# A change to a kernel

A Trainium2 kernel in raw Bass. Each change is traced through the code before it is run; then its result is given, and at the end why.

## The inputs

The reference program's inputs, by name, type and shape:

~~~text
x: float32 [12500, 256]
src: int32 [200000]
dst: int32 [200000]
L0_gnn_W: float32 [256, 256]
L0_gnn_att_src: float32 [4, 64]
L0_gnn_att_dst: float32 [4, 64]
L0_gnn_bias: float32 [256]
L0_gnn_ln_gamma: float32 [256]
L0_gnn_ln_beta: float32 [256]
L0_mix_w_norm1: float32 [256]
L0_mix_w_qkv: float32 [256, 768]
L0_mix_w_out: float32 [256, 256]
L0_mix_b_out: float32 [256]
L0_mix_w_norm2: float32 [256]
L0_ffn_gamma: float32 [256]
L0_ffn_beta: float32 [256]
L0_ffn_Wr: float32 [256, 8]
L0_ffn_br: float32 [8]
L0_ffn_W1: float32 [8, 256, 512]
L0_ffn_b1: float32 [8, 512]
L0_ffn_W2: float32 [8, 512, 256]
L0_ffn_b2: float32 [8, 256]
~~~

## The kernel

This version passes the check below. Parts that the changes do not touch are left out, as marked.

~~~python
from contextlib import ExitStack, contextmanager
import concourse.bass as bass
from concourse import mybir
P = 128
N = 12500
D = 256
E = 200000
TILES = (N + P - 1) // P
TAIL = N - (TILES - 1) * P
NP = TILES * P
GH = 4
GF = D // GH
MH = 8
MF = D // MH
C = D // P
SUM = D + GH
ROW = D + 2 * GH
WIDE = D + 4 * GH
G = 4
SPAN = G * P
SUPERS = -(-E // SPAN)
RING = 6
TURN = RING * G
TURNS = -(-SUPERS // RING)
# ... lines 25 to 32 stand in the diff
SPAN_BITS = SPAN.bit_length() - 1
assert all(x * INVERSE >> INVERSE_BITS == x // RING for x in range(SUPERS))
assert PAIRS % PAIR_RING == 0 and PAIRS <= 512 and SUPERS <= 512
EPART = 125
ECOL = E // EPART
NO_NODE = (1 << 15) - 1
SPREAD = 50.0
FAR = 1e30
EXPERTS = 8
# ... lines 42 to 49 left out
I32 = mybir.dt.int32
# ... lines 51 to 59 left out
def allocate(nc, ctx):
    def sb(name, shape, dt=F32):
        return ctx.enter_context(nc.sbuf_tensor(name, shape, dt))
# ... lines 63 to 65 left out
    s.src_table = nc.dram_tensor("src_table", [P * COLS, 1], I32).ap()
    s.dst_row = nc.dram_tensor("dst_row", [P * COLS, 1], I16).ap()
    s.src_placed = nc.dram_tensor("src_placed", [P * COLS, 1], I32).ap()
# ... lines 69 to 73 left out
    s.big = sb("big", [P, TILES * SUM])
    s.x_tiles = s.big[:, 0:(TILES + 1) * D].rearrange("p (t d) -> p t d", d=D)
    s.sums = s.big[:, :].rearrange("p (t d) -> p t d", d=SUM)
# ... lines 77 to 90 left out
    before = nc.snapshot_sems()
# ... lines 92 to 109 left out
def from_item(eng, sem, n, first, value):
    if not isinstance(n, int) or n >= first:
        eng.wait_ge(sem, value)
def fixed(eng, value):
    return value if isinstance(value, int) else eng.snap(value)
# ... lines 115 to 124 left out
def project(nc, s, x, src_table, dst_row, dst, W, att_src, att_dst, w_norm1, w_qkv):
    with ExitStack() as ctx:
        def sb(name, shape, dt=F32):
            return ctx.enter_context(nc.sbuf_tensor(name, shape, dt))
        def psum(name, shape):
            return ctx.enter_context(nc.psum_tensor(name, shape, F32))
# ... lines 131 to 155 left out
        probe = sb("probe", [P, 1], I32)
        found = sb("found", [P, 1], I32)
# ... lines 158 to 169 left out
        w_ready = sem("a_w_ready")
# ... lines 171 to 204 left out
        with nc.Block() as block:
# ... lines 206 to 231 left out
            def _(g):
# ... lines 233 to 248 left out
                g.tensor_scalar(s.valid[:, :], node_id[:, :], float(N), None, ALU.is_lt).then_inc(consts, 1)
# ... lines 250 to 253 left out
                while step:
                    g.tensor_scalar(cand[:, :], pos[:, :], float(step), None, ALU.add).then_inc(pool_step, 1)
                    g.wait_ge(pool_step, n + 1)
                    g.tensor_scalar(probe[:, :], cand[:, :], float(E), -1.0, ALU.min, ALU.add).then_inc(pool_step, 1)
                    g.tensor_scalar(inside[:, :], cand[:, :], float(E), float(step), ALU.is_le, ALU.mult).then_inc(pool_step, 1)
# ... lines 259 to 272 left out
            def _(v):
# ... lines 274 to 279 left out
                for c in range(C):
                    for a in range(2):
                        first = D + 2 * GH * a
                        v.tensor_reduce(w_ext[:, c, first:first + GH],
                                        att_w[:, 2 * c + a, :].rearrange("p (h f) -> p h f", h=GH), AX.X, ALU.add).then_inc(w_ready, 1)
                v.wait_ge(w_ready, 2 * C)
                for c in range(C):
                    for a in range(2):
                        first = D + 2 * GH * a
                        v.tensor_scalar(w_ext[:, c, first + GH:first + 2 * GH], w_ext[:, c, first:first + GH], 0.2, None,
                                        ALU.mult).then_inc(w_ready, 1)
                for c in range(C):
                    v.tensor_scalar(wq[:, c, :], wq[:, c, :], wn[:, c:c + 1], None, ALU.mult).then_inc(w_ready, 1)
# ... lines 293 to 356 left out
            def _(act):
# ... lines 358 to 361 left out
                def copy_rT(t, u):
                    act.wait_ge(rT_psum, t + 1)
                    act.activation(rT[:, u, :, :], ps_t[:, u, 0:D].rearrange("p (c n) -> p c n", c=C), ACT.Copy).then_inc(rT_ready, 1)
                copy_rT(0, 0)
                with act.Fori(0, TILES - 1, 2) as t0:
                    for u in range(2):
                        t = t0 + u
                        act.wait_ge(k_min, t + 1)
                        act.activation(values[:, u, :], ps_kv[:, u, D:2 * D], ACT.Copy).then_inc(v_ready, 1)
                        act.activation(k_exp[:, u, :], k_exp[:, u, :], ACT.Exp).then_inc(k_expd, 1)
                        act.wait_ge(q_min, t + 1)
                        act.activation(q_exp[:, u, :], q_exp[:, u, :], ACT.Exp).then_inc(q_expd, 1)
                        copy_rT(t + 1, 1 - u)
            @block.tensor
            def _(pe):
                pe.wait_ge(consts, 9)
                pe.wait_ge(w_ready, 5 * C)
                def transpose_r(t, u):
                    pe.wait_ge(r_ready, t + 1)
                    for c in range(C):
                        mm = pe.transpose(ps_t[:, u, c * P:(c + 1) * P], r[:, u, c * P:(c + 1) * P], s.ident[:, :])
                    mm.then_inc(rT_psum, 1)
# ... lines 384 to 389 left out
                with pe.Fori(0, TILES - 1, 2) as t0:
                    for u in range(2):
# ... lines 392 to 394 left out
                        for c in range(C):
                            mm = pe.matmul(ps_kv[:, u, :], rT[:, u, c, :], wq[:, c, D:3 * D], start=(c == 0), stop=(c == C - 1))
                        mm.then_inc(kv_psum, 1)
                        pe.wait_ge(q_free, t + 1)
                        for m in range(C):
                            for c in range(C):
                                mm = pe.matmul(ps_q[:, u, m * P:(m + 1) * P], wq[:, c, m * P:(m + 1) * P], rT[:, u, c, :],
                                               start=(c == 0), stop=(c == C - 1))
                        mm.then_inc(q_psum, 1)
                        pe.wait_ge(h_free, t + 1)
                        for c in range(C):
                            mm = pe.matmul(ps_h[:, 0:WIDE], rT[:, u, c, :], w_ext[:, c, :], start=(c == 0), stop=(c == C - 1))
                        mm.then_inc(h_psum, 1)
# ... lines 408 to 417 left out
def check_inputs(nc, s, dst):
    with ExitStack() as ctx:
        def sb(name, shape, dt=F32):
            return ctx.enter_context(nc.sbuf_tensor(name, shape, dt))
        here = sb("i_here", [P, ECOL], I32)
        behind = sb("i_behind", [P, ECOL], I32)
# ... lines 424 to 431 left out
        with nc.Block() as block:
            @block.sync
            def _(sp):
                rows = EPART - 1
                sp.dma_start(here[0:EPART, :], dst.rearrange("(p c) -> p c", p=EPART)).then_inc(dst_in, 16)
# ... lines 437 to 444 left out
            def _(v):
# ... lines 446 to 452 left out
                v.tensor_tensor(here[0:EPART, :], here[0:EPART, :], behind[0:EPART, :], ALU.subtract).then_inc(step, 1)
                v.wait_ge(step, 2)
                v.wait_ge(signs_ready, 1)
                v.tensor_reduce(signs[0:EPART, 0:1], here[0:EPART, :], AX.X, ALU.max).then_inc(signs_ready, 1)
# ... lines 457 to 463 left out
def faulty(eng, s, k):
    return eng.value_load(s.fault[0:1, k:k + 1], min_val=0, max_val=1)
def sort_by_window(nc, s, dst_table):
    with ExitStack() as ctx:
        def sb(name, shape, dt=F32):
            return ctx.enter_context(nc.sbuf_tensor(name, shape, dt))
        def sem(name):
            return nc.alloc_semaphore(name=name)
        every_src = sb("j_every_src", [P, COLS], I32)
        every_dst = sb("j_every_dst", [P, COLS], I32)
        window_i = sb("j_window_i", [P, COLS], I32)
        window = sb("j_window", [P, COLS])
        before = sb("j_before", [P, P])
        hot = sb("j_hot", [P, P])
# ... lines 478 to 485 left out
        entry = sb("j_entry", [P, 1])
        pos_i = sb("j_pos_i", [P, 1], I32)
        col_i = sb("j_col_i", [P, 1], I32)
        entry_i = sb("j_entry_i", [P, 1], I32)
        src_now = sb("j_src_now", [P, 1], I32)
        dst_now = sb("j_dst_now", [P, 1], I16)
        ps_rank = ctx.enter_context(nc.psum_tensor("j_ps_rank", [P, 512], F32))
        ps_count = ctx.enter_context(nc.psum_tensor("j_ps_count", [P, 512], F32))
# ... lines 494 to 496 left out
        hot_ready = sem("j_hot_ready")
# ... lines 498 to 502 left out
        with nc.Block() as block:
# ... lines 504 to 529 left out
            def _(pe):
                with pe.If(faulty(pe, s, 0) != 0):
                    with pe.Fori(0, COLS) as c:
                        pe.wait_ge(hot_ready, c + 1)
                        pe.matmul(ps_count[:, 0:P], s.ones[:, :], hot[:, :], start=True, stop=True).then_inc(counted, 1)
                    pe.wait_ge(masked, 2)
                    with pe.Fori(0, COLS) as c:
                        pe.wait_ge(hot_ready, c + (COLS + 1))
                        pe.matmul(ps_count[:, 0:P], s.ones[:, :], hot[:, :], start=True, stop=True)
                        pe.matmul(ps_rank[:, 0:P], before[:, :], hot[:, :], start=True, stop=True).then_inc(counted, 1)
            @block.vector
            def _(v):
                with v.If(faulty(v, s, 0) != 0):
# ... lines 543 to 547 left out
                    v.tensor_scalar(window[:, :], window_i[:, :], float(P - 1), None, ALU.min).then_inc(step, 1)
                    v.wait_ge(step, 4)
                    def one_hot(c):
                        v.tensor_scalar(hot[:, :], s.row_iota[:, :], window[:, bass.ds(c, 1)], None, ALU.is_equal).then_inc(hot_ready, 1)
                    with v.Fori(0, COLS) as c:
                        one_hot(c)
# ... lines 554 to 566 left out
                    def place_chunk(c, u, turn, n):
                        one_hot(c)
                        from_item(v, scattered[1 - u], c, 1, turn * 32 + 32 * u)
# ... lines 570 to 574 left out
                        v.tensor_tensor(own[:, :], place[:, :], hot[:, :], ALU.mult).then_inc(step, 1)
# ... lines 576 to 585 left out
                        v.scalar_tensor_tensor(part[:, :], col[:, :], -float(P), pos[:, :], ALU.mult, ALU.add).then_inc(step, 1)
                        v.wait_ge(step, n + 8)
                        v.scalar_tensor_tensor(entry[:, :], part[:, :], float(COLS), col[:, :], ALU.mult, ALU.add).then_inc(step, 1)
                        v.wait_ge(step, n + 9)
                        v.wait_ge(placed_parts, c * 2 + 2)
                        v.tensor_copy(entry_i[:, :], entry[:, :]).then_inc(placed, 1)
# ... lines 592 to 596 left out
def plan_pairs(nc, s, plan):
    with ExitStack() as ctx:
        def sb(name, shape, dt=F32):
            return ctx.enter_context(nc.sbuf_tensor(name, shape, dt))
        def sem(name):
            return nc.alloc_semaphore(name=name)
        past_i = sb("past_i", [P, 1], I32)
# ... lines 604 to 606 left out
        after = sb("after", [P, PAIRS])
        crossed = sb("crossed", [P, SUPERS + 1])
        super_f = sb("super_f", [1, PAIRS])
        turn_i = sb("turn_i", [1, PAIRS], I32)
# ... lines 611 to 613 left out
        ps_window = ctx.enter_context(nc.psum_tensor("plan_ps_window", [P, 512], F32))
        ps_crossed = ctx.enter_context(nc.psum_tensor("plan_ps_crossed", [P, 512], F32))
# ... lines 616 to 619 left out
        tables = sem("b_tables")
# ... lines 621 to 623 left out
        with nc.Block() as block:
# ... lines 625 to 631 left out
            def _(pe):
                pe.wait_ge(masks, 2)
                pe.matmul(ps_window[:, 0:PAIRS], s.ones[0:WINDOWS, :], after[0:WINDOWS, :], start=True, stop=True)
                pe.matmul(ps_crossed[:, 0:SUPERS + 1], s.ones[0:WINDOWS, :], crossed[0:WINDOWS, :], start=True, stop=True).then_inc(counted, 1)
            @block.vector
            def _(v):
# ... lines 638 to 640 left out
                v.tensor_scalar(past_i[:, :], past_i[:, :], SPAN_BITS, None, ALU.arith_shift_right).then_inc(step, 1)
                v.wait_ge(step, 2)
                v.tensor_copy(past_super[:, :], past_i[:, :]).then_inc(step, 1)
                v.wait_ge(step, 3)
                v.tensor_tensor(end_pair[:, :], past_super[:, :], s.part_id[:, :], ALU.add).then_inc(step, 1)
                v.wait_ge(counts_set, 1)
                v.tensor_scalar(crossed[:, :], count[:, 0:SUPERS + 1], past_super[:, 0:1], None, ALU.is_gt).then_inc(masks, 1)
                v.wait_ge(step, 4)
                v.tensor_scalar(after[:, :], count[:, 0:PAIRS], end_pair[:, 0:1], None, ALU.is_gt).then_inc(masks, 1)
# ... lines 650 to 664 stand in the diff
                                peak_all[:, :].unsqueeze(1).to_broadcast([P, TILES, GH]), ALU.add).then_inc(shifted, 1)
                v.wait_ge(shifted, 2)
                v.scalar_tensor_tensor(s.shift[:, :, GH:2 * GH], sloped[:, :, :], 0.2, sloped[:, :, :],
                                       ALU.mult, ALU.max).then_inc(shifted, 1)
                v.memset(s.big[:, :], 0.0).then_inc(shifted, 1)
def shift_by_target(nc, s, plan):
    with ExitStack() as ctx:
        def sb(name, shape, dt=F32):
            return ctx.enter_context(nc.sbuf_tensor(name, shape, dt))
        def sem(name):
            return nc.alloc_semaphore(name=name)
        index = sb("l_index", [P, G], I32)
        targets = sb("l_targets", [P, SPAN], I16)
        rows = sb("l_rows", [P, G, ROW])
        away = sb("l_away", [P, G, P])
        wide = sb("l_wide", [P, G, GH, P])
        reach = sb("l_reach", [P, G, GH, P])
        best = sb("l_best", [P, GH, G])
        best_of = sb("l_best_of", [P, GH])
        peaks = sb("l_peaks", [P, TILES, GH])
        ps_wide = ctx.enter_context(nc.psum_tensor("l_ps_wide", [P, G, 512], F32))
        edges_in = sem("l_edges_in")
        rows_in = sem("l_rows_in")
        step = sem("l_step")
        wide_ready = sem("l_wide_ready")
        turned = sem("l_turned")
        folded = sem("l_folded")
        STEPS = 3 + 2 * G
        with nc.Block() as block:
            @block.sync
            def _(sp):
# ... lines 696 to 702 stand in the diff
                          .then_inc(edges_in, 16)
            @block.gpsimd
            def _(g):
                with g.If(faulty(g, s, 1) != 0):
                    with g.Fori(0, PAIRS) as n:
                        g.wait_ge(edges_in, n * 32 + 32)
                        g.sem_inc(s.wait_seen, 1)
                        for k in range(G):
                            g.indirect_dma_start(rows[:, k, :], None, s.node_rows,
                                                 bass.IndirectOffsetOnAxis(ap=index[:, k:k + 1], axis=0)).then_inc(rows_in, 16)
            @block.tensor
            def _(pe):
                with pe.If(faulty(pe, s, 1) != 0):
                    with pe.Fori(0, PAIRS) as n:
                        pe.wait_ge(wide_ready, n + 1)
                        for k in range(G):
                            for h in range(GH):
                                mm = pe.matmul(ps_wide[:, k, h * P:(h + 1) * P], wide[:, k, h, :], s.ident[:, :], start=True, stop=True)
                        mm.then_inc(turned, 1)
            @block.vector
            def _(v):
                with v.If(faulty(v, s, 1) != 0):
                    v.tensor_copy(peaks[:, :, :], s.scores[:, :, 0:GH]).then_inc(folded, 1)
                    with v.Fori(0, PAIRS) as n:
                        w = v.value_load(plan.window[0:1, bass.ds(n, 1)], min_val=0, max_val=WINDOWS - 1)
# ... lines 728 to 730 left out
                        v.tensor_scalar(away[:, :, :], targets[:, :].rearrange("p (g n) -> p g n", g=G), plan.node_id[:, bass.ds(n, 1)], -1.0,
                                        ALU.is_equal, ALU.add).then_inc(step, 1)
                        v.wait_ge(rows_in, n * (16 * G) + 16 * G)
                        v.tensor_copy(wide[:, :, :, :],
                                      rows[:, :, D:D + GH].unsqueeze(3).to_broadcast([P, G, GH, P])).then_inc(wide_ready, 1)
# ... lines 736 to 739 left out
                        for k in range(G):
                            v.tensor_tensor(reach[:, k, :, :], ps_wide[:, k, :].rearrange("p (h n) -> p h n", h=GH),
                                            away[:, k, :].unsqueeze(1).to_broadcast([P, GH, P]), ALU.add).then_inc(step, 1)
                        v.wait_ge(step, m + (2 + G))
                        for k in range(G):
                            v.tensor_reduce(best[:, :, k:k + 1], reach[:, k, :, :], AX.X, ALU.max).then_inc(step, 1)
                        v.wait_ge(step, m + (2 + 2 * G))
                        v.tensor_reduce(best_of[:, :], best[:, :, :], AX.X, ALU.max).then_inc(step, 1)
                        v.wait_ge(step, m + (3 + 2 * G))
                        mine = peaks[:, bass.ds(w, 1), :].rearrange("p t h -> p (t h)")
                        v.tensor_tensor(mine, mine, best_of[:, :], ALU.max).then_inc(folded, 1)
                    v.wait_ge(folded, PAIRS + 1)
                    v.tensor_tensor(peaks[:, :, :], peaks[:, :, :], s.scores[:, :, GH:2 * GH], ALU.add).then_inc(step, 1)
                    v.wait_ge(step, PAIRS * STEPS + 1)
                    v.scalar_tensor_tensor(s.shift[:, :, GH:2 * GH], peaks[:, :, :], 0.2, peaks[:, :, :],
                                           ALU.mult, ALU.max).then_inc(step, 1)
def attend_edges(nc, s, plan):
    with ExitStack() as ctx:
        def sb(name, shape, dt=F32):
            return ctx.enter_context(nc.sbuf_tensor(name, shape, dt))
        def sem(name):
            return nc.alloc_semaphore(name=name)
        index = sb("index", [P, 2, TURN], I32)
        targets = sb("targets", [P, RING, SPAN], I16)
        rows = sb("rows", [P, RING, G, ROW])
        ident_h = sb("ident_h", [P, P], BF16)
# ... lines 766 to 777 stand in the diff
        ps_sum = ctx.enter_context(nc.psum_tensor("ps_sum", [P, 2, 512], F32))
        zeros_set = sem("c_zeros_set")
        zeros_stored = sem("c_zeros_stored")
        index_in = [sem(f"c_index_in{b}") for b in range(2)]
        targets_in = [sem(f"c_targets_in{j}") for j in range(RING)]
        rows_in = [sem(f"c_rows_in{j}") for j in range(RING)]
        arrived = sem("c_arrived")
        slot_free = sem("c_slot_free")
        table_step = sem("c_table_step")
        table_ready = sem("c_table_ready")
        hotT_ready = sem("c_hotT_ready")
        turned = sem("c_turned")
        hot_ready = sem("c_hot_ready")
# ... lines 791 to 795 left out
        w_ready = sem("c_w_ready")
        msg_ready = sem("c_msg_ready")
        sum_psum = sem("c_sum_psum")
        sum_added = sem("c_sum_added")
        UNROLL = 2 * RING
        LOOPS = SUPERS // UNROLL
        KEEP = RING - 1
        with nc.Block() as block:
            @block.sync
            def _(sp):
                table = s.src_table.rearrange("(p c) o -> p (c o)", p=P)
                def fetch_targets(q, j):
                    sp.dma_start(targets[:, j, :], s.dst_row[bass.ds(q * SPAN, SPAN), :].rearrange("n o -> (n o)").partition_broadcast(P))\
# ... lines 809 to 811 left out
                def track(q, m, turn, more=True, more_index=True):
                    j = m % RING
                    sp.wait_ge(rows_in[j], turn * (16 * G) + 16 * G)
                    sp.wait_ge(targets_in[j], turn * 16 + 16)
                    sp.sem_inc(arrived, 1)
                    if isinstance(q, int) and q < KEEP:
                        return
                    weighed = sp.value_load(plan.pairs_before[0:1, bass.ds(q - (KEEP - 1), 1)], min_val=1, max_val=PAIRS)
                    sp.wait_ge(msg_ready, weighed)
                    sp.sem_inc(slot_free, 1)
                    if more:
                        fetch_targets(q + 1, (m + 1) % RING)
                    if more_index and j == RING - 1:
                        fetch_index(turn + 2, m // RING)
                fetch_index(0, 0)
                fetch_index(1, 1)
                for q in range(RING):
                    fetch_targets(q, q)
                for m in range(UNROLL):
                    track(m, m, m // RING)
                with sp.Fori(1, LOOPS) as i:
                    for m in range(UNROLL):
                        track(i * UNROLL + m, m, i * 2 + m // RING)
                for q in range(LOOPS * UNROLL, SUPERS):
                    track(q, q % UNROLL, q // RING, q + 1 < SUPERS, q // RING + 2 < TURNS)
            @block.gpsimd
            def _(g):
                g.memset(zeros[:, :, :], 0.0).then_inc(zeros_set, 1)
                def gather(q, m, two_turns):
                    j = m % RING
                    b = m // RING
# ... lines 843 to 845 left out
                    if not isinstance(q, int) or q >= RING:
                        g.wait_ge(slot_free, q - (RING - 1))
                        g.sem_inc(s.wait_seen, 1)
                    for k in range(G):
                        g.indirect_dma_start(rows[:, j, k, :], None, s.node_rows,
                                             bass.IndirectOffsetOnAxis(ap=index[:, b, j * G + k:j * G + k + 1], axis=0)).then_inc(rows_in[j], 16)
# ... lines 852 to 856 left out
                for q in range(LOOPS * UNROLL, SUPERS):
                    gather(q, q % UNROLL, q // UNROLL)
            def in_pairs(eng, steps, lag):
                in_step(eng, steps, lag, PAIRS, PAIR_HEAD, PAIR_RING)
            @block.vector
            def _(v):
                v.tensor_copy(ident_h[:, :], s.ident[:, :]).then_inc(table_ready, 1)
                v.tensor_tensor(reach[:, :, 0:GH], s.shift[:, :, 0:GH], s.shift[:, :, GH:2 * GH], ALU.subtract).then_inc(table_step, 1)
                v.scalar_tensor_tensor(reach[:, :, GH:2 * GH], s.shift[:, :, 0:GH], 0.2, s.shift[:, :, GH:2 * GH],
                                       ALU.mult, ALU.subtract).then_inc(table_step, 1)
                v.wait_ge(table_step, 2)
                for q in range(PARTS):
                    v.tensor_copy(reach_parts[:, :, q, :], reach[:, :, :]).then_inc(table_ready, 1)
                    if q + 1 < PARTS:
# ... lines 871 to 882 stand in the diff
                def fold(n, j, turn):
                    v.wait_ge(tgt_psum, n + 1)
                    v.tensor_reduce(e1[:, j % 2, :, :],
# ... lines 886 to 892 stand in the diff
                def leaky(n, j, turn):
# ... lines 894 to 924 stand in the diff
                    act.dma_start(s.expert_in[a * P:b * P, :].rearrange("(t p) d -> p t d", p=P), zeros[:, 0:b - a, :]).then_inc(zeros_stored, 16)
                in_pairs(act, [bound, copy_hot, weights], [1, 0, 1])
                act.wait_ge(zeros_stored, 16 * -(-EX_TILES // ZERO_TILES))
            @block.tensor
            def _(pe):
                pe.wait_ge(table_ready, 1 + PARTS)
                def turn_hot(n, j, turn):
                    pe.wait_ge(hotT_ready, n + 1)
                    from_item(pe, hot_ready, n, 2, n - 1)
# ... lines 934 to 941 stand in the diff
                        mm = pe.matmul(ps_tgt[:, j % 2, k * wide:(k + 1) * wide], hotT[:, j % 2, k * P:(k + 1) * P],
                                       reach_parts[:, bass.ds(w, 1), :, :].rearrange("p t q k -> p (t q k)"), start=True, stop=True)
                    mm.then_inc(tgt_psum, 1)
                def sum_pair(n, j, turn):
                    pe.wait_ge(msg_ready, n + 1)
# ... lines 947 to 953 stand in the diff
def combine(nc, s, x, gat_bias, w_out, b_out):
    with ExitStack() as ctx:
        def sb(name, shape, dt=F32):
            return ctx.enter_context(nc.sbuf_tensor(name, shape, dt))
        def psum(name):
            return ctx.enter_context(nc.psum_tensor(name, [P, 2, 512], F32))
        def sem(name):
            return nc.alloc_semaphore(name=name)
        h_row = sb("h_row", [P, 2, ROW])
# ... lines 963 to 982 left out
        loaded = [sem(f"d_loaded{u}") for u in range(2)]
# ... lines 984 to 998 left out
        with nc.Block() as block:
            @block.sync
            def _(sp):
# ... lines 1002 to 1005 left out
                def load(t, u, rows):
                    sp.wait_ge(tile_done, t + 1)
                    sp.dma_start(h_row[:, u, :], s.node_rows[bass.ds(t * P, P), :]).then_inc(loaded[u], 16)
                    sp.dma_start(q_in[:, u, :], s.queries[bass.ds(t * P, P), :]).then_inc(loaded[u], 16)
                    sp.dma_start(x_row[0:rows, u, :], x[bass.ds(t * P, rows), :]).then_inc(loaded[u], 16)
                with sp.Fori(0, TILES - 3, 2) as t0:
                    load(t0, 0, P)
                    load(t0 + 1, 1, P)
                load(TILES - 2, 0, P)
                load(TILES - 1, 1, TAIL)
# ... lines 1016 to 1026 left out
            def _(act):
                act.wait_ge(self_step, 4)
                act.activation(self_w[:, :, :], self_t[:, :, :], ACT.Exp).then_inc(self_exp, 1)
                def tile(t, t0, u, first):
                    act.wait_ge(loaded[u], 24 * t0 + 48)
                    act.wait_ge(tile_done, t + 1)
                    act.activation(xn[:, u, :], x_row[:, u, :], ACT.Identity, bias=s.ln_bias[:, bass.ds(t, 1)],
                                   scale=s.ln_scale[:, bass.ds(t, 1)]).then_inc(xn_ready, 1)
                    act.wait_ge(headsT_psum, t + 1)
                    act.activation(headsT[:, u, :, :], ps_at[:, u, 0:D].rearrange("p (c n) -> p c n", c=C),
                                   ACT.Copy).then_inc(headsT_ready, 1)
# ... lines 1038 to 1050 left out
            def _(pe):
                pe.wait_ge(w_in, 48)
                with pe.Fori(0, TILES - 1, 2) as t0:
                    for u in range(2):
# ... lines 1055 to 1057 left out
                        for c in range(C):
                            mm = pe.matmul(ps_a[:, u, c * (P + 4):(c + 1) * (P + 4)], q_in[:, u, c * P:(c + 1) * P], s.kv[:, c, :],
                                           start=True, stop=True)
                        mm.then_inc(attended, 1)
                        pe.wait_ge(heads_ready, t + 1)
                        for c in range(C):
                            mm = pe.transpose(ps_at[:, u, c * P:(c + 1) * P], heads[:, u, c * P:(c + 1) * P], s.ident[:, :])
                        mm.then_inc(headsT_psum, 1)
                        pe.wait_ge(headsT_ready, t + 1)
                        for c in range(C):
                            mm = pe.matmul(ps_o[:, u, 0:D], headsT[:, u, c, :], wo[:, c, :], start=(c == 0), stop=(c == C - 1))
                        mm.then_inc(out_psum, 1)
            @block.vector
            def _(v):
# ... lines 1072 to 1079 left out
                v.tensor_tensor(self_t[:, :, :], self_w[:, :, :], s.sums[:, :, D:SUM], ALU.add).then_inc(self_step, 1)
# ... lines 1081 to 1083 left out
                with v.Fori(0, TILES - 1, 2) as t0:
                    for u in range(2):
# ... lines 1086 to 1088 left out
                        def per_head(table):
                            return table[:, bass.ds(t, 1), :].rearrange("p t h -> p (t h)").unsqueeze(2).to_broadcast([P, GH, GF])
# ... lines 1091 to 1100 left out
                        for c in range(C):
                            mm = v.tensor_tensor(heads[:, u, c * P:(c + 1) * P].rearrange("p (j m) -> p j m", j=4),
                                                 att[:, c, 0:P].rearrange("p (j m) -> p j m", j=4),
                                                 z[:, 1, 4 * c:4 * c + 4].unsqueeze(2).to_broadcast([P, 4, MF]), ALU.mult)
                        mm.then_inc(heads_ready, 1)
# ... lines 1106 to 1121 left out
def join(nc, s, x, gamma, beta, w_norm2):
    with ExitStack() as ctx:
        def sb(name, shape, dt=F32):
            return ctx.enter_context(nc.sbuf_tensor(name, shape, dt))
# ... lines 1126 to 1145 left out
        loaded = [sem(f"e_loaded{u}") for u in range(2)]
# ... lines 1147 to 1160 left out
        with nc.Block() as block:
            @block.sync
            def _(sp):
# ... lines 1164 to 1167 left out
                def load(t, u, rows):
                    sp.wait_ge(tile_done, t + 1)
                    sp.dma_start(hh[:, u, :], s.mixed[bass.ds(t * P, P), :]).then_inc(loaded[u], 16)
                    sp.dma_start(x_row[0:rows, u, :], x[bass.ds(t * P, rows), :]).then_inc(loaded[u], 16)
                with sp.Fori(0, TILES - 3, 2) as t0:
                    load(t0, 0, P)
                    load(t0 + 1, 1, P)
                load(TILES - 2, 0, P)
                load(TILES - 1, 1, TAIL)
# ... lines 1177 to 1187 left out
            def _(act):
# ... lines 1189 to 1192 left out
                with act.Fori(0, TILES - 1, 2) as t0:
                    for u in range(2):
                        t = t0 + u
                        act.wait_ge(tile_done, t + 1)
                        act.activation(yl[:, u, :], s.sums[:, bass.ds(t, 1), 0:D].rearrange("p t d -> p (t d)"), ACT.Identity,
                                       bias=b_gat[:, bass.ds(t, 1)], scale=a_gat[:, bass.ds(t, 1)]).then_inc(yl_ready, 1)
                        act.wait_ge(loaded[u], 16 * t0 + 32)
                        act.activation(hr[:, u, :], hh[:, u, :], ACT.Copy, scale=a_mix[:, bass.ds(t, 1)]).then_inc(hr_ready, 1)
# ... lines 1201 to 1237 left out
def route(nc, s, gamma, beta, Wr, br):
    with ExitStack() as ctx:
        def sb(name, shape, dt=F32):
            return ctx.enter_context(nc.sbuf_tensor(name, shape, dt))
        def psum(name):
            return ctx.enter_context(nc.psum_tensor(name, [P, 2, 512], F32))
# ... lines 1244 to 1304 left out
        HALF = TILES // 2
        with nc.Block() as block:
# ... lines 1307 to 1333 left out
            def _(act):
# ... lines 1335 to 1339 left out
                def centre(t, u):
                    act.activation(centred[:, u, :], flat(s.sums, t, slice(0, D)), ACT.Identity,
                                   bias=b_in[:, bass.ds(t, 1)], scale=a_in[:, bass.ds(t, 1)]).then_inc(centred_ready, 1)
                def copy_rowsT(t, u):
                    act.wait_ge(rowsT_psum, t + 1)
                    act.activation(rowsT[:, u, :, :], ps_t[:, u, 0:D].rearrange("p (c n) -> p c n", c=C), ACT.Copy).then_inc(rowsT_ready, 1)
# ... lines 1346 to 1354 left out
                act.activation(odds[:, :], gap[:, :], ACT.Exp).then_inc(odds_ready, 1)
            @block.tensor
            def _(pe):
                pe.wait_ge(w_in, 64)
                with pe.Fori(0, TILES - 1, 2) as t0:
                    for u in range(2):
                        t = t0 + u
                        pe.wait_ge(rows_ready, t + 1)
                        for c in range(C):
                            mm = pe.transpose(ps_t[:, u, c * P:(c + 1) * P], rows[:, u, c * P:(c + 1) * P], s.ident[:, :])
                        mm.then_inc(rowsT_psum, 1)
                        pe.wait_ge(rowsT_ready, t + 1)
                        for c in range(C):
                            mm = pe.matmul(ps_l[:, u, 0:EXPERTS], rowsT[:, u, c, :], wr[:, c, :], start=(c == 0), stop=(c == C - 1))
                        mm.then_inc(logit_psum, 1)
                pe.wait_ge(consts, 6)
                pe.wait_ge(taken_ready, 1)
                for k in range(2):
                    part = taken[:, k * HALF:(k + 1) * HALF, :].rearrange("p t e -> p (t e)")
                    pe.matmul(ps_rank[:, k, 0:HALF * EXPERTS], earlier[:, :], part, start=True, stop=True)
                    mm = pe.matmul(ps_tot[:, k, 0:HALF * EXPERTS], s.ones[:, :], part, start=True, stop=True)
                mm.then_inc(ranked, 1)
            @block.vector
            def _(v):
# ... lines 1379 to 1413 left out
                for k, table in enumerate((logits, work)):
                    done(v.tensor_reduce(best[:, k, :], table[:, :, :], AX.X, ALU.max))
                    done(v.tensor_tensor(work2[:, :, :], table[:, :, :], over_experts(best[:, k, :]), ALU.is_ge))
                    done(v.scalar_tensor_tensor(place[:, :, :], work2[:, :, :], -float(EXPERTS), lane[:, :, :], ALU.mult, ALU.add))
# ... lines 1418 to 1436 left out
                done(v.tensor_scalar(tiles_i[:, :], running[:, TILES - 1, :], float(P - 1), None, ALU.add))
# ... lines 1438 to 1445 left out
                done(v.scalar_tensor_tensor(place[:, :, :], tile_start[:, :].unsqueeze(1).to_broadcast(TE), float(P), work[:, :, :], ALU.mult, ALU.add))
# ... lines 1447 to 1449 left out
                done(v.tensor_copy(s.slot[:, :, :], slot_f[:, :, :]))
                for e in range(EXPERTS):
                    done(v.scalar_tensor_tensor(owner[:, 1 - e % 2, :], tile_id[:, :], tile_end[0:1, e:e + 1], owner[:, e % 2, :], ALU.is_ge, ALU.add))
                done(v.tensor_scalar(s.expert_of[:, :], owner[:, EXPERTS % 2, :], float(EXPERTS - 1), None, ALU.min))
def scatter_rows(nc, s):
    with ExitStack() as ctx:
        rows = ctx.enter_context(nc.sbuf_tensor("g_rows", [P, 4, D], F32))
        index = ctx.enter_context(nc.sbuf_tensor("g_index", [P, 4, 2], I32))
        loaded = [nc.alloc_semaphore(name=f"g_loaded{j}") for j in range(4)]
        scattered = [[nc.alloc_semaphore(name=f"g_scattered{j}_{k}") for k in range(2)] for j in range(4)]
        indexed = nc.alloc_semaphore(name="g_indexed")
        with nc.Block() as block:
            @block.sync
            def _(sp):
                def load(t, j, turn):
                    row = fixed(sp, t * P)
                    times = fixed(sp, turn * 16)
                    for k in range(2):
                        from_item(sp, scattered[j][k], t, 4, times)
                    sp.dma_start(rows[:, j, :], s.ffn_in[bass.ds(row, P), :]).then_inc(loaded[j], 16)
                in_step(sp, [load], [0], TILES, 6, 4)
            @block.gpsimd
            def _(g):
                def scatter(t, j, turn, count=P):
                    g.wait_ge(loaded[j], turn * 16 + 16)
                    g.sem_inc(s.wait_seen, 1)
                    g.tensor_copy(index[:, j, :], s.slot[:, :, bass.ds(t, 1)].rearrange("p k t -> p (k t)")).then_inc(indexed, 1)
# ... lines 1477 to 1488 left out
def run_experts(nc, s, W1, b1, W2, b2):
    with ExitStack() as ctx:
        def sb(name, shape, dt=F32):
            return ctx.enter_context(nc.sbuf_tensor(name, shape, dt))
        def psum(name):
            return ctx.enter_context(nc.psum_tensor(name, [P, 2, 512], F32))
# ... lines 1495 to 1509 left out
        loaded = [sem(f"x_loaded{j}") for j in range(EX_RING)]
# ... lines 1511 to 1520 left out
        def expert(eng, n):
            return eng.value_load(s.expert_of[0:1, bass.ds(n, 1)], min_val=0, max_val=EXPERTS - 1)
        with nc.Block() as block:
            @block.sync
            def _(sp):
# ... lines 1526 to 1531 left out
                def load(n, j, turn):
                    row = fixed(sp, n * P)
                    from_item(sp, rowsT_psum, n, EX_RING, n - EX_RING + 1)
                    sp.dma_start(rows[:, j, :], s.expert_in[bass.ds(row, P), :]).then_inc(loaded[j], 16)
# ... lines 1536 to 1539 left out
                in_tiles(sp, [load, store], [0, EX_HEAD])
# ... lines 1541 to 1544 left out
            def _(pe):
                pe.wait_ge(w_in, WEIGHTS)
                def turn_rows(n, j, turn):
                    pe.wait_ge(loaded[j], turn * 16 + 16)
                    from_item(pe, rowsT_ready, n, 2, n - 1)
                    for c in range(C):
                        mm = pe.transpose(ps_t[:, j % 2, c * P:(c + 1) * P], rows[:, j, c * P:(c + 1) * P], s.ident[:, :])
                    mm.then_inc(rowsT_psum, 1)
                def up(n, j, turn):
                    pe.wait_ge(w1_ready, n + 1)
                    pe.wait_ge(rowsT_ready, n + 1)
                    from_item(pe, act_ready, n, 2, n - 1)
                    for k in range(HC):
                        for c in range(C):
                            a = c * HID + k * P
                            mm = pe.matmul(ps_hT[:, j % 2, k * P:(k + 1) * P], w1_now[:, j % 2, a:a + P], rowsT[:, j % 2, c, :],
                                           start=(c == 0), stop=(c == C - 1))
                    mm.then_inc(hT_psum, 1)
                def down(n, j, turn):
                    e = expert(pe, n)
                    pe.wait_ge(act_ready, n + 1)
                    from_item(pe, out_ready, n, 2, n - 1)
                    for c in range(HC):
                        mm = pe.matmul(ps_out[:, j % 2, 0:D], actT[:, j % 2, c, :],
                                       w2[:, bass.ds(e, 1), c * D:(c + 1) * D].rearrange("p e n -> p (e n)"),
                                       start=(c == 0), stop=(c == HC - 1))
                    mm.then_inc(out_psum, 1)
# ... lines 1572 to 1584 left out
            def _(v):
# ... lines 1586 to 1589 left out
                def add_bias(n, j, turn):
                    e = expert(v, n)
                    v.wait_ge(out_psum, n + 1)
                    from_item(v, stored[j], n, EX_RING, turn * 16)
                    v.tensor_tensor(outs[:, j, :], ps_out[:, j % 2, 0:D], flat(b2_b, e, slice(0, D)), ALU.add).then_inc(out_ready, 1)
                def place_w1(n, j, turn):
                    e = expert(v, n)
                    from_item(v, hT_psum, n, 2, n - 1)
                    v.tensor_copy(w1_now[:, j % 2, :], w1[:, bass.ds(e, 1), :].rearrange("p e n -> p (e n)")).then_inc(w1_ready, 1)
                in_tiles(v, [copy_rowsT, place_w1, add_bias], [0, 0, 3])
def finish(nc, s, out):
    with ExitStack() as ctx:
        def sb(name, shape, dt=F32):
            return ctx.enter_context(nc.sbuf_tensor(name, shape, dt))
# ... lines 1604 to 1606 left out
        index = sb("k_index", [P, 4, 2], I32)
# ... lines 1608 to 1614 left out
        with nc.Block() as block:
            @block.gpsimd
            def _(g):
                def gather(t, j, turn):
                    count = TAIL if isinstance(t, int) and t == TILES - 1 else P
                    from_item(g, summed, t, 4, t - 3)
                    g.tensor_copy(index[:, j, :], s.slot[:, :, bass.ds(t, 1)].rearrange("p k t -> p (k t)")).then_inc(indexed, 1)
# ... lines 1622 to 1629 left out
            def _(v):
                def first(t, j, turn):
                    from_item(v, summed, t, 2, t - 1)
# ... lines 1633 to 1635 left out
                def second(t, j, turn):
                    v.wait_ge(halfway, t + 1)
                    from_item(v, stored[j], t, 4, turn * 16)
# ... lines 1639 to 1654 left out
def program(nc, x, src_table, dst_row, dst_table, dst, W, att_src, att_dst, gat_bias, ln_gamma, ln_beta, w_norm1, w_qkv, w_out, b_out, w_norm2,
            gamma, beta, Wr, br, W1, b1, W2, b2, out):
    with ExitStack() as ctx:
        def sb(name, shape, dt=F32):
            return ctx.enter_context(nc.sbuf_tensor(name, shape, dt))
        s = allocate(nc, ctx)
        s.fault = sb("fault", [P, 2], I32)
        s.state_mean = sb("state_mean", [P, TILES])
        s.state_var = sb("state_var", [P, TILES])
        s.slot = sb("slot", [P, 2, TILES], I32)
        s.weight = sb("weight", [P, 2, TILES])
        s.expert_of = sb("expert_of", [1, EX_TILES], I32)
        s.gat_stat = ctx.enter_context(nc.semaphore("gat_stat"))
        s.wait_seen = ctx.enter_context(nc.semaphore("wait_seen"))
        s.mix_stat = ctx.enter_context(nc.semaphore("mix_stat"))
        with stage(nc):
            project(nc, s, x, src_table, dst_row, dst, W, att_src, att_dst, w_norm1, w_qkv)
# ... lines 1672 to 1679 stand in the diff
            sort_by_window(nc, s, dst_table)
            plan_pairs(nc, s, plan)
            shift_by_target(nc, s, plan)
            attend_edges(nc, s, plan)
        with stage(nc), ExitStack() as stats_ctx:
            s.gat_stats = stats_ctx.enter_context(nc.sbuf_tensor("gat_stats", [P, TILES, 6], F32))
            s.mix_stats = stats_ctx.enter_context(nc.sbuf_tensor("mix_stats", [P, TILES, 6], F32))
            combine(nc, s, x, gat_bias, w_out, b_out)
            join(nc, s, x, ln_gamma, ln_beta, w_norm2)
# ... lines 1689 to 1719 left out
~~~

## The check

Each version is built for the chip and then run in the instruction-level simulator with its race detector on. The run must end, and the outputs must be finite and agree with the reference within bounds. A version can fail by a data race, a semaphore race, a deadlock, NaN or inf, wrong values, a read of memory that it has not written, or a refusal by the build. The simulator fills memory that was never written with NaN and refuses most reads of bytes that still belong to an earlier tile.

## Change 1, to the kernel above

~~~diff
--- before.py
+++ after.py
@@ -25,8 +25,10 @@
 COLS = TURNS * TURN
 WINDOWS = TILES
 PAIRS = SUPERS + WINDOWS - 1
-PAIR_RING = 4
+PAIR_RING = 8
 PAIR_HEAD = PAIR_RING
+MSGS = 4
+ENTRY = 4
 PARTS = 3
 INVERSE_BITS = 10
 INVERSE = -(-(1 << INVERSE_BITS) // RING)
@@ -650,15 +652,17 @@
                 v.wait_ge(counted, 1)
                 v.tensor_scalar(plan.node_id[:, :], ps_window[:, 0:PAIRS], float(P), s.part_id[:, 0:1], ALU.mult, ALU.add).then_inc(tables, 1)
                 v.tensor_copy(plan.window[0:1, :], ps_window[0:1, 0:PAIRS]).then_inc(tables, 1)
+                for k in (1, 3):
+                    v.tensor_copy(plan.entry[0:1, :, k], ps_window[0:1, 0:PAIRS]).then_inc(tables, 1)
                 v.tensor_tensor(plan.pairs_before[0:1, :], count[0:1, 0:SUPERS + 1], ps_crossed[0:1, 0:SUPERS + 1], ALU.add).then_inc(tables, 1)
                 v.tensor_tensor(super_f[0:1, :], count[0:1, 0:PAIRS], ps_window[0:1, 0:PAIRS], ALU.subtract).then_inc(step, 1)
                 v.wait_ge(step, 5)
-                v.tensor_scalar(plan.arrival[0:1, :], super_f[0:1, :], 1.0, None, ALU.add).then_inc(tables, 1)
+                v.tensor_scalar(plan.entry[0:1, :, 2], super_f[0:1, :], 1.0, None, ALU.add).then_inc(tables, 1)
                 v.tensor_scalar(turn_i[0:1, :], super_f[0:1, :], float(INVERSE), None, ALU.mult).then_inc(step, 1)
                 v.wait_ge(step, 6)
                 v.tensor_scalar(turn_i[0:1, :], turn_i[0:1, :], INVERSE_BITS, None, ALU.arith_shift_right).then_inc(step, 1)
                 v.wait_ge(step, 7)
-                v.scalar_tensor_tensor(plan.slot[0:1, :], turn_i[0:1, :], -float(RING), super_f[0:1, :], ALU.mult, ALU.add).then_inc(tables, 1)
+                v.scalar_tensor_tensor(plan.entry[0:1, :, 0], turn_i[0:1, :], -float(RING), super_f[0:1, :], ALU.mult, ALU.add).then_inc(tables, 1)
                 v.tensor_copy(s.shift[:, :, 0:GH], s.scores[:, :, GH:2 * GH]).then_inc(shifted, 1)
                 v.wait_ge(reduced, 1)
                 v.tensor_tensor(sloped[:, :, :], s.scores[:, :, GH:2 * GH],
@@ -696,7 +700,7 @@
                 with sp.If(faulty(sp, s, 1) != 0):
                     table = s.src_table.rearrange("(p c) o -> p (c o)", p=P)
                     with sp.Fori(0, PAIRS) as n:
-                        past = sp.value_load(plan.arrival[0:1, bass.ds(n, 1)], min_val=1, max_val=SUPERS)
+                        past = sp.value_load(plan.entry[0:1, bass.ds(n, 1), 2], min_val=1, max_val=SUPERS)
                         sp.wait_ge(folded, n + 1)
                         sp.dma_start(index[:, :], table[:, bass.ds(past * G - G, G)]).then_inc(edges_in, 16)
                         sp.dma_start(targets[:, :], s.dst_row[bass.ds(past * SPAN - SPAN, SPAN), :].rearrange("n o -> (n o)").partition_broadcast(P))\
@@ -766,12 +770,12 @@
         reach = sb("reach", [P, TILES, 2 * GH])
         reach_parts = sb("reach_parts", [P, TILES, PARTS, 2 * GH], BF16)
         hotT = sb("hotT", [P, 2, SPAN], BF16)
-        hot = sb("hot", [P, PAIR_RING, SPAN])
+        hot = sb("hot", [P, MSGS, SPAN])
         e1 = sb("e1", [P, 2, G, 2 * GH])
         e2 = sb("e2", [P, 2, G, 2 * GH])
         e3 = sb("e3", [P, 2, G, GH])
         e4 = sb("e4", [P, 2, G, GH])
-        msg = sb("msg", [P, PAIR_RING, G, SUM])
+        msg = sb("msg", [P, MSGS, G, SUM])
         zeros = sb("c_zeros", [P, ZERO_TILES, D])
         ps_hot = ctx.enter_context(nc.psum_tensor("ps_hot", [P, 2, 1024], BF16))
         ps_tgt = ctx.enter_context(nc.psum_tensor("ps_tgt", [P, 2, 512], F32))
@@ -871,12 +875,18 @@
                         v.wait_ge(table_ready, q + 2)
                         v.tensor_tensor(reach[:, :, :], reach[:, :, :], reach_parts[:, :, q, :], ALU.subtract).then_inc(table_step, 1)
                         v.wait_ge(table_step, q + 3)
-                def slot(n):
-                    return v.value_load(plan.slot[0:1, bass.ds(n, 1)], min_val=0, max_val=RING - 1)
+                windows = [v.alloc_register(f"window{k}") for k in range(PAIR_RING)]
+                slots = [v.alloc_register(f"slot{k}") for k in range(4)]
+                arrivals = [v.alloc_register(f"arrival{k}") for k in range(2)]
+                unused = v.alloc_register("unused")
+                def slot(j):
+                    return v.snap(slots[j % 4], min_val=0, max_val=RING - 1)
+                def look_up(n, j, turn):
+                    v.load([slots[j % 4], windows[j], arrivals[j % 2], unused],
+                           plan.entry[0:1, bass.ds(n, 1), :].rearrange("o n k -> o (n k)"))
                 def one_hot(n, j, turn):
-                    past = v.value_load(plan.arrival[0:1, bass.ds(n, 1)], min_val=1, max_val=SUPERS)
-                    here = slot(n)
-                    v.wait_ge(arrived, past)
+                    here = slot(j)
+                    v.wait_ge(arrived, v.snap(arrivals[j % 2], min_val=1, max_val=SUPERS))
                     from_item(v, tgt_psum, n, 2, n - 1)
                     v.tensor_scalar(hotT[:, j % 2, :], targets[:, bass.ds(here, 1), :].rearrange("p j n -> p (j n)"),
                                     plan.node_id[:, bass.ds(n, 1)], None, ALU.is_equal).then_inc(hotT_ready, 1)
@@ -886,7 +896,7 @@
                                     ps_tgt[:, j % 2, 0:G * PARTS * 2 * GH].rearrange("p (g q k) -> p g k q", g=G, q=PARTS),
                                     AX.X, ALU.add).then_inc(tgt_folded, 1)
                 def score(n, j, turn):
-                    here = slot(n)
+                    here = slot(j)
                     v.wait_ge(tgt_folded, n + 1)
                     v.tensor_tensor(e2[:, j % 2, :, :], rows[:, bass.ds(here, 1), :, D:ROW].rearrange("p j g k -> p (j g) k"),
                                     e1[:, j % 2, :, :], ALU.add).then_inc(scored, 1)
@@ -894,31 +904,32 @@
                     v.wait_ge(scored, n + 1)
                     v.tensor_tensor(e3[:, j % 2, :, :], e2[:, j % 2, :, 0:GH], e2[:, j % 2, :, GH:2 * GH], ALU.max).then_inc(e_ready, 1)
                 def weigh(n, j, turn):
-                    here = slot(n)
+                    here = slot(j)
                     v.wait_ge(w_ready, n + 1)
-                    v.tensor_tensor(msg[:, j, :, 0:D].rearrange("p g (h f) -> p g h f", h=GH),
+                    m = msg[:, j % MSGS, :, :]
+                    v.tensor_tensor(m[:, :, 0:D].rearrange("p g (h f) -> p g h f", h=GH),
                                     rows[:, bass.ds(here, 1), :, 0:D].rearrange("p j g (h f) -> p (j g) h f", h=GH),
-                                    msg[:, j, :, D:SUM].unsqueeze(3).to_broadcast([P, G, GH, GF]), ALU.mult).then_inc(msg_ready, 1)
+                                    m[:, :, D:SUM].unsqueeze(3).to_broadcast([P, G, GH, GF]), ALU.mult).then_inc(msg_ready, 1)
                 def add_sum(n, j, turn):
-                    w = v.value_load(plan.window[0:1, bass.ds(n, 1)], min_val=0, max_val=WINDOWS - 1)
+                    w = v.snap(windows[j], min_val=0, max_val=WINDOWS - 1)
                     v.wait_ge(sum_psum, n + 1)
                     from_item(v, sum_added, n, 1, n)
                     dest = s.sums[:, bass.ds(w, 1), :].rearrange("p t d -> p (t d)")
                     v.tensor_tensor(dest, dest, ps_sum[:, j % 2, 0:SUM], ALU.add).then_inc(sum_added, 1)
-                in_pairs(v, [fold, add_sum, score, one_hot, leaky, weigh], [1, 4, 1, 0, 1, 2])
+                in_pairs(v, [one_hot, fold, add_sum, score, leaky, weigh, look_up], [1, 2, 6, 2, 2, 3, 0])
             @block.scalar
             def _(act):
                 def copy_hot(n, j, turn):
                     act.wait_ge(turned, n + 1)
-                    from_item(act, sum_psum, n, PAIR_RING, n - (PAIR_RING - 1))
-                    act.activation(hot[:, j, :], ps_hot[:, j % 2, 0:SPAN], ACT.Copy).then_inc(hot_ready, 1)
+                    from_item(act, sum_psum, n, MSGS, n - (MSGS - 1))
+                    act.activation(hot[:, j % MSGS, :], ps_hot[:, j % 2, 0:SPAN], ACT.Copy).then_inc(hot_ready, 1)
                 def bound(n, j, turn):
                     act.wait_ge(e_ready, n + 1)
                     act.activation(e4[:, j % 2, :, :], e3[:, j % 2, :, :], ACT.Relu, scale=-1.0).then_inc(e_bounded, 1)
                 def weights(n, j, turn):
                     act.wait_ge(e_bounded, n + 1)
-                    from_item(act, sum_psum, n, PAIR_RING, n - (PAIR_RING - 1))
-                    act.activation(msg[:, j, :, D:SUM], e4[:, j % 2, :, :], ACT.Exp, scale=-1.0).then_inc(w_ready, 1)
+                    from_item(act, sum_psum, n, MSGS, n - (MSGS - 1))
+                    act.activation(msg[:, j % MSGS, :, D:SUM], e4[:, j % 2, :, :], ACT.Exp, scale=-1.0).then_inc(w_ready, 1)
                 act.wait_ge(zeros_set, 1)
                 for a in range(0, EX_TILES, ZERO_TILES):
                     b = min(a + ZERO_TILES, EX_TILES)
@@ -934,8 +945,11 @@
                     for k in range(G):
                         mm = pe.transpose(ps_hot[:, j % 2, k * P:(k + 1) * P], hotT[:, j % 2, k * P:(k + 1) * P], ident_h[:, :])
                     mm.then_inc(turned, 1)
+                windows = [pe.alloc_register(f"pe_window{k}") for k in range(4)]
                 def target_scores(n, j, turn):
-                    w = pe.value_load(plan.window[0:1, bass.ds(n, 1)], min_val=0, max_val=WINDOWS - 1)
+                    if j % 4 == 0:
+                        pe.load(windows, plan.window[0:1, bass.ds(n, 4)])
+                    w = pe.snap(windows[j % 4], min_val=0, max_val=WINDOWS - 1)
                     from_item(pe, tgt_folded, n, 2, n - 1)
                     wide = PARTS * 2 * GH
                     for k in range(G):
@@ -947,7 +961,7 @@
                     pe.wait_ge(hot_ready, n + 1)
                     from_item(pe, sum_added, n, 2, n - 1)
                     for k in range(G):
-                        mm = pe.matmul(ps_sum[:, j % 2, 0:SUM], hot[:, j, k * P:(k + 1) * P], msg[:, j, k, :],
+                        mm = pe.matmul(ps_sum[:, j % 2, 0:SUM], hot[:, j % MSGS, k * P:(k + 1) * P], msg[:, j % MSGS, k, :],
                                        start=(k == 0), stop=(k == G - 1))
                     mm.then_inc(sum_psum, 1)
                 in_pairs(pe, [turn_hot, target_scores, sum_pair], [0, 0, 3])
@@ -1672,8 +1686,7 @@
         with stage(nc), ExitStack() as plan_ctx:
             plan = Plan()
             plan.window = plan_ctx.enter_context(nc.sbuf_tensor("window", [1, PAIRS], I32))
-            plan.arrival = plan_ctx.enter_context(nc.sbuf_tensor("arrival", [1, PAIRS], I32))
-            plan.slot = plan_ctx.enter_context(nc.sbuf_tensor("ring_slot", [1, PAIRS], I32))
+            plan.entry = plan_ctx.enter_context(nc.sbuf_tensor("pair_entry", [1, PAIRS, ENTRY], I32))
             plan.pairs_before = plan_ctx.enter_context(nc.sbuf_tensor("pairs_before", [1, SUPERS + 1], I32))
             plan.node_id = plan_ctx.enter_context(nc.sbuf_tensor("pair_node_id", [P, PAIRS], F32))
             check_inputs(nc, s, dst)
~~~

### Trace

1. Hunks in order.
- Constants: `PAIR_RING` 4 to 8, so `PAIR_HEAD` is 8; new `MSGS = 4`, `ENTRY = 4`.
- `plan_pairs`: `plan.entry[0:1, :, k]` receives window (k = 1, 3), arrival (k = 2) and ring slot (k = 0); `tables` gets two more increments.
- `shift_by_target`: the SP load of `past` reads `plan.entry[..., 2]`.
- `attend_edges` buffers: `hot` and `msg` sized by `MSGS`.
- Vector: register arrays `windows` (8), `slots` (4), `arrivals` (2), `unused`; new `look_up`; `one_hot`, `score`, `weigh`, `add_sum` use `snap`; new order and lags.
- Scalar: `hot` and `msg` indexed `j % MSGS`; waits use `MSGS`.
- Tensor: four window registers loaded once per four pairs; `sum_pair` indexed by `j % MSGS`.
- `program`: `arrival` and `ring_slot` replaced by `pair_entry` [1, PAIRS, 4] int32.

2. Constants. `SUPERS` = ceil(200000/512) = 391, `WINDOWS` = 98, `PAIRS` = 488. 488 % 8 = 0 and 488 <= 512, so the assert holds. After a head of 8 there are 480 pairs, 60 trips of 8. The body of `in_step` is left out; its call with count 98, head 6, ring 4 shows the same form (92 = 23 * 4). The largest lag, 6, is below the head of 8.

3. Who writes `plan.entry` before it is read? k = 1 and 3 come from `v.tensor_copy(plan.entry[0:1, :, k], ps_window[0:1, 0:PAIRS])` after `counted`; k = 2 follows `v.wait_ge(step, 5)`; k = 0 follows `v.wait_ge(step, 7)`. All four words of every pair are written, so the four-word load reads nothing unwritten, `unused` included. The writes are int32 with a stride of 16 bytes in SBUF by VectorE, element aligned. One PSUM input each is legal. Readers stand in later blocks. `tables` ends at 7 instead of 5; no printed line waits on it, and any wait in the lines left out is not judged. The SP load takes one element with the arrival bounds 1 to 391, matching k = 2.

4. Does the load order match? `v.load([slots[j % 4], windows[j], arrivals[j % 2], unused], ...)` takes words 0, 1, 2, 3: slot, window, arrival, window. They agree.

5. Are registers overwritten early? In trip m the Vector order is `one_hot(m-1)`, `fold(m-2)`, `add_sum(m-6)`, `score(m-2)`, `leaky(m-2)`, `weigh(m-3)`, `look_up(m)`.
At m = 10, `look_up(10)` writes slots[2], windows[2], arrivals[0]. The earlier owner of slots[2] is pair 6, last used by `weigh(6)` in trip 9. The owner of windows[2] is pair 2, used by `add_sum(2)` in trip 8. The owner of arrivals[0] is pair 8, used by `one_hot(8)` in trip 9. All are finished uses. At m = 0 only `look_up(0)` runs, and `one_hot(0)` at trip 1 finds its values. In the drain, trip 493 runs `add_sum(487)` with windows[7], not replaced since trip 487.

6. Could a value go stale? Every use calls `v.snap(...)` again after the load, within the trip, which is the form that keeps a rewritten register correct. No value is built from the register itself.

7. Tensor registers: `if j % 4 == 0: pe.load(windows, plan.window[0:1, bass.ds(n, 4)])`. Lag is 0, so n is a multiple of 4: 0, 4, ..., 484, and 484 + 4 = 488 stays in bounds. With head 8 the loop starts at j = 0, so the load precedes the uses at j = 1, 2, 3.

8. Buffers `hot` and `msg`. `copy_hot(12)` writes hot[0] after sum_psum >= 9, so `sum_pair(8)` has ended. `weights(12)` carries the same wait. `weigh(12)` waits w_ready >= 13, which follows it. 8 is a multiple of 4, so `j % MSGS` equals n % 4. In the first trips `from_item` with first = `MSGS` starts waiting at n = 4 with value 1, the first reuse.

9. Two-deep buffers under the new lags, at n = 10.
- hotT: `one_hot(10)` waits tgt_psum >= 9, so `target_scores(8)` and the earlier `turn_hot(8)` have ended; matmuls complete in program order.
- e1: `fold(10)` in trip 12 follows `leaky(9)`, which waited scored >= 10, so `score(8)` has ended.
- e2: `score(10)` in trip 12 follows `weigh(8)` in trip 11, which waited w_ready >= 9; that stems from `weights(8)`, `bound(8)`, `leaky(8)`.
- e3: the same chain shows `bound(8)` over before `leaky(10)`.
- e4: `bound(10)` waits for `leaky(10)`, which is behind w_ready >= 9, so `weights(8)` has ended.
- ps_tgt: `target_scores(10)` waits tgt_folded >= 9, fold of pair 8.
- ps_sum: `sum_pair(10)` waits sum_added >= 9, the addition of pair 8; `add_sum(10)` waits sum_psum >= 11. ps_sum alternates by an even ring, so its two banks stay apart.
- sums: `add_sum(n)` waits sum_added >= n, so two additions to one window are ordered.

10. Can the lag of 6 on `add_sum` close a cycle? PE trip m: `turn_hot(m)`, `target_scores(m)`, `sum_pair(m-3)`. The last waits for `add_sum(m-5)`, in Vector trip m+1. To reach it Vector needs `one_hot(m)` (target_scores(m-2)), `fold(m-1)` (target_scores(m-1)), and sum_pair(m-5) from PE trip m-2. All precede PE trip m's `sum_pair`. Vector trip m also needs `weigh(m-3)`, hence `weights(m-3)` in ScalarE trip m-2, which needs turn_hot(m-2) and sum_pair(m-6) (PE trip m-3) and sum_pair(m-7). All earlier.
`turn_hot(m)` needs `one_hot(m)`, first in Vector trip m+1, and copy_hot(m-2). Vector trip m needs only target_scores(m-2) and ScalarE trip m-2. ScalarE trip m needs `leaky(m-1)` and `turn_hot(m)`, both reached with Vector trip m+1, whose `weigh(m-2)` needs only ScalarE trip m-1. No cycle.

11. Does the drain stop? PE `sum_pair(487)` needs `add_sum(485)`, in Vector trip 491, which needs sum_pair(485), already issued. It ends.

12. Ring of supers. `one_hot(n)` still leads `weigh` by two pairs (1 against 3, formerly 0 against 2). When it stands at super s, pairs through n-3 are weighed, so at worst super s-3 is complete. SP `track(s-1)` asks only for supers through s-6. The gathers into a reused slot still follow `slot_free`, which follows `msg_ready`; `one_hot` and `score` of a pair precede its `weigh`. Closed.

13. Space. `pair_entry` takes 488 * 16 = 7808 bytes against 3904 for the two tables removed, a growth of 3904. `hot` and `msg` keep four slots. `c_zeros` and the common buffers are partly left out, so the total cannot be formed; the printed large ones (big 101,920; rows 25,344; msg 16,640; hot 8192; targets 6144) do not approach about 208 KiB.

14. Build side. Vector holds 15 lasting registers plus the snaps of an eight-pair body, and PE four. Whether the register supply is enough, and whether `load` takes four registers from a [1, 4] pattern, is not settled by the printed lines; the Trainium skill does not say. The spare `unused` register matches the width of the load exactly, so the operand is consistent.

15. Weighing. No race, stale register, bad index or cycle was found. The riskiest new access is the late `windows[j]` read in `add_sum`, closed by the eight-deep ring against a lag of 6; the remaining doubt is register supply at the build. The forecast is a pass.

Verdict before the run: it passes the check (chance of passing: 80 in 100).

### Result

The version was refused by the build.

~~~text
loaded_wait: it waits on a semaphore against a value that is loaded from memory and that nothing bounds; a chip waits for ever on a negative one: load it with value_load(min_val=, max_val=), which asserts them, or wait against max(value, 0): ['DVE_DVE_arrival0_snap_2592', 'DVE_DVE_arrival0_snap_2634', 'DVE_DVE_arrival0_snap_2714', 'DVE_DVE_arrival0_snap_2804', 'DVE_DVE_arrival0_snap_2933', 'DVE_DVE_arrival0_snap_3059', 'DVE_DVE_arrival0_s
~~~

## Trying a fix

The message says that a semaphore wait takes a value loaded from memory which nothing bounds, and that a negative one would wait for ever. Its names, `DVE_DVE_arrival0_snap_2592` and the rest up to where it is cut, point to register `arrival0` on VectorE. `look_up` fills `arrivals[j % 2]` with `v.load`, and `one_hot` waits with `v.wait_ge(arrived, v.snap(arrivals[j % 2], min_val=1, max_val=SUPERS))`. The range given to `snap` does not count as an asserted bound here. The change set this off by replacing the `value_load` with bounds 1 and `SUPERS`. A repair can wait against `max(value, 0)` or assert the arrival before the wait. Reading word 2 with `value_load` inside `one_hot` does so in a form that `shift_by_target` already uses. The printed snaps of slots and windows only index buffers; no wait takes them.

~~~diff
--- before.py
+++ after.py
@@ -878,14 +878,14 @@
                 windows = [v.alloc_register(f"window{k}") for k in range(PAIR_RING)]
                 slots = [v.alloc_register(f"slot{k}") for k in range(4)]
-                arrivals = [v.alloc_register(f"arrival{k}") for k in range(2)]
-                unused = v.alloc_register("unused")
+                unused = [v.alloc_register(f"unused{k}") for k in range(2)]
                 def slot(j):
                     return v.snap(slots[j % 4], min_val=0, max_val=RING - 1)
                 def look_up(n, j, turn):
-                    v.load([slots[j % 4], windows[j], arrivals[j % 2], unused],
+                    v.load([slots[j % 4], windows[j], unused[0], unused[1]],
                            plan.entry[0:1, bass.ds(n, 1), :].rearrange("o n k -> o (n k)"))
                 def one_hot(n, j, turn):
                     here = slot(j)
-                    v.wait_ge(arrived, v.snap(arrivals[j % 2], min_val=1, max_val=SUPERS))
+                    past = v.value_load(plan.entry[0:1, bass.ds(n, 1), 2], min_val=1, max_val=SUPERS)
+                    v.wait_ge(arrived, past)
                     from_item(v, tgt_psum, n, 2, n - 1)
                     v.tensor_scalar(hotT[:, j % 2, :], targets[:, bass.ds(here, 1), :].rearrange("p j n -> p (j n)"),
~~~

The arrival wait now rests on an asserted value from 1 to 391, and the word it reads is written in `plan_pairs`. The four-word load keeps its width, and one lasting register fewer is held. Slots keep their four registers and windows their eight, so their reuse distances stay. The new risks are the registers of the bounded loads in an eight-pair body, and a second refusal, hidden so far, of the snapped indices. A pass is more likely than not. Chance of passing: 77 in 100.

The patched version passed the check.

The run confirms that the bounded load satisfies the build and that no second fault stood behind it; the patched version was not run on a chip. The patch cures the fault for the check. It gives up one part of the change: the arrival is again loaded per pair by a load of its own, and the shared load's word 2 now goes unused, as its word 3 already did. Slots and windows still come from that load. The run did not test the edits apart.

## Why change 1 failed

The rule comes from the build's message: a value loaded from memory may not enter a semaphore wait if nothing bounds it; asserted bounds or a maximum with 0 serve. Before the change, `past = v.value_load(plan.arrival[0:1, bass.ds(n, 1)], min_val=1, max_val=SUPERS)` gave `one_hot` that assertion. Likewise, `sp.wait_ge(msg_ready, weighed)` takes its value from a `value_load` with bounds.

On a chip. The build refuses this version, so no program exists and nothing reaches a chip.

The trace in hindsight. Step 6 asked only whether a value could go stale and rested on "Every use calls `v.snap(...)` again after the load". It never asked whether a snapped value carries a bound that a wait may rely on. Step 14 looked at the build side but weighed only register supply and the operands of `load`. Step 15 then named register supply as "the remaining doubt" and forecast a pass, which was false.

The diff showed the difference: a removed `value_load` with bounds had fed `v.wait_ge(arrived, past)`, and a bare `v.load` took its place. On SP, `past` stayed a `value_load` although its table changed. A list of the new register values, split into those that reach a `wait_ge` and those that reach an index, would have left `arrivals` as the one to check.

Steps 5, 8 and 10 hold on the reuse of registers, the four-slot buffers and the absence of a cycle. The patched version keeps the lags and ring sizes on which they rest, and it passed.

To carry over. When a `value_load` with bounds is replaced by a raw multi-register `load` and `snap`, check each value that reaches a `wait_ge`: this build wants it bounded, for instance asserted by `value_load` or clamped by a maximum with 0, and the bounds passed to `snap` do not count.
